# A change to a kernel

A Trainium2 kernel in Tile. Each change is traced through the code before it is run; then its result is given, and at the end why.

## The inputs

From the reference program:

~~~python
kernel_name = 'mk_gnn_preln_d1_gnn_r8_1a4c0d'
_drawn_inputs = setup_inputs
def setup_inputs(seed: int=0):
    np.random.seed(seed)
    _w = jnp.asarray
    def _rec_inputs():
        import jax
        import jax.numpy as jnp
        _gk = jax.random.key(seed)
        x = -0.0005121 + 1.001 * jax.random.normal(jax.random.fold_in(_gk, 1), (6250, 64), jnp.float32)
        _s = jax.random.randint(jax.random.fold_in(_gk, 2), (100000,), 0, 6250, jnp.int32)
        _d = jax.random.randint(jax.random.fold_in(_gk, 3), (100000,), 0, 6250, jnp.int32)
        _loop = jnp.arange(6250, dtype=jnp.int32)
        src = jnp.concatenate([_s, _d, _loop])
        dst = jnp.concatenate([_d, _s, _loop])
        _o = jnp.argsort(dst, stable=True)
        src = src[_o]
        dst = dst[_o]
        edge_attr_64 = -8.16379e-05 + 0.999858 * jax.random.normal(jax.random.fold_in(_gk, 12), (206250, 64), jnp.float32)
        return (x, src, dst, edge_attr_64)
    x, src, dst, edge_attr_64 = _rec_inputs()
    def _L0_gnn_setup():
        import jax, jax.numpy as jnp
        import numpy as np
        N_NODES = 6250
        N_EDGES = 200000
        HID = 64
        key = jax.random.key(seed)
        ks = jax.random.split(key, 8)
        node_feat = jax.random.normal(ks[0], (N_NODES, HID), dtype=jnp.float32)
        edge_feat = jax.random.normal(ks[1], (N_EDGES, HID), dtype=jnp.float32)
        src = jax.random.randint(ks[2], (N_EDGES,), 0, N_NODES, dtype=jnp.int32)
        dst = jax.random.randint(ks[3], (N_EDGES,), 0, N_NODES, dtype=jnp.int32)
        s1 = 1.0 / np.sqrt(HID)
        s2 = 1.0 / np.sqrt(2 * HID)
        W1 = jax.random.uniform(ks[4], (HID, 2 * HID), jnp.float32, -s1, s1)
        b1 = jax.random.uniform(ks[5], (2 * HID,), jnp.float32, -s1, s1)
        W2 = jax.random.uniform(ks[6], (2 * HID, HID), jnp.float32, -s2, s2)
        b2 = jax.random.uniform(ks[7], (HID,), jnp.float32, -s2, s2)
        return {'node_feat': node_feat, 'edge_feat': edge_feat, 'src': src, 'dst': dst, 'W1': W1, 'b1': b1, 'W2': W2, 'b2': b2}
    _L0_gnn_all = _L0_gnn_setup()
    _L0_gnn_in = {k: v for k, v in _L0_gnn_all.items() if k in ('W1', 'b1', 'W2', 'b2')}
    del _L0_gnn_all
    return {'x': x, 'src': src, 'dst': dst, 'edge_attr_64': edge_attr_64, 'L0_gnn_W1': _L0_gnn_in['W1'], 'L0_gnn_b1': _L0_gnn_in['b1'], 'L0_gnn_W2': _L0_gnn_in['W2'], 'L0_gnn_b2': _L0_gnn_in['b2']}
def setup_inputs(seed=0):
    import zlib
    import numpy as np
    out = dict(_drawn_inputs(seed))
    spreads = {}
    factors = {'L0_gnn_b1': 7.07, 'L0_gnn_b2': 3.761}
    for name, (base, spread) in spreads.items():
        noise = np.random.default_rng([zlib.crc32(name.encode()), seed]).standard_normal(out[name].shape)
        drawn = base * np.exp(spread * noise) if base else spread * noise
        out[name] = jnp.asarray(drawn.astype(out[name].dtype))
    for name, factor in factors.items():
        out[name] = (out[name] * factor).astype(out[name].dtype)
    return out
~~~

## The kernel

This version passes the check below. Parts that the changes do not touch are left out, as marked.

~~~python
import struct
from contextlib import ExitStack
import concourse.bass as bass
import concourse.tile as tile
from concourse import mybir
from concourse.bass import ds
from concourse.masks import make_identity
from concourse._compat import with_exitstack
F32 = mybir.dt.float32
BF16 = mybir.dt.bfloat16
I32 = mybir.dt.int32
I16 = mybir.dt.int16
# ... lines 13 to 16 left out
OP = mybir.AluOpType
AX = mybir.AxisListType
PSUM = bass.MemoryType.PSUM
P = 128
N = 6250
E = 206250
D = 64
# ... lines 24 to 26 left out
J = 8
G = -(-E // (P * J))
GN = 256
GB = 2
W = 42
CN = 42
JQ = 4
JP = 3
CT = JQ * JP
# ... lines 36 to 38 left out
WQ = 18
QP = 32
assert WQ <= QP and JQ * QP == 128 and QS[-1] + WQ == CN
WR = 64
WR_BITS = 6
ACOLS = N + W + WR
GP = 20
GA = G - GP
EA = GA * P * J
JL = 4
assert (E - (G - 1) * P * J) <= P * JL and J % JL == 0
HI = 49
LO_BITS = 7
DST_BITS = 13
V = 3
SLOTS = 127
NX = 14
BT = 84
BN = V * BT
NW = 23
SB = 3
ST = 6
STEPS = BT // ST
FRESH = 8
SC = ST * V
TURNS = (13, 8, 3)
# ... lines 65 to 67 left out
SECOND = (10, 11, 12, 13, 14, 15, 16)
PART = (0, 0, 12, 12, 24, 24, 36, 36, HI)
CHUNKS = ((9, 9), (11, 11), (13, 13))
FEATS = 6
FIRST_CHUNKS = ((13, 13), (14, 14), (14, 14))
# ... lines 73 to 78 stand in the diff
LAST_GROUPS = (1, 5)
LAYERS = {11: 2, 5: 2}
BY_VECTOR = 24
BTL = 56
PAIR = 2 * ST
WPC = 64
TILES = (NW - 1) * BT + BTL
NWIN = TILES - NX
NS = NWIN * V
IC = -(-NWIN // P)
# ... lines 89 to 91 left out
CV = CN // V
assert NC * CN == NS and BN % CN == 0 and CV * V == CN and NX == CV
RC = P // JQ
NT = -(-NC // RC)
L1 = 256
NR = GN * P * J // L1 // P
Q1 = 64
QA = Q1 + P
assert Q1 % 32 == 0 and Q1 + 96 <= GA < QA
# ... lines 101 to 104 left out
WE = 4
MARK = 0x4300
DIGIT_BITS = 0x4200
# ... lines 108 to 125 stand in the diff
def gnn_kernel(ctx: ExitStack, tc: tile.TileContext, x, src_t, dst_t, dst_g, edge, w1, b1, w2, b2, out):
    nc = tc.nc
    start = [b * BN - (NX * V if b > SB else 0) for b in range(NW)] + [NS]
    while start[-1] < N:
        start.append(min(start[-1] + BN, N))
# ... lines 131 to 135 left out
    def columns_of_block(b):
        return BN if b < NW - 1 else BTL * V
    def block_of(n):
        b = min(n // STEPS, NW - 1)
        return b, n - b * STEPS
    consts = ctx.enter_context(tc.tile_pool(name="consts", bufs=1))
    dram = ctx.enter_context(tc.tile_pool(name="dram", bufs=1, space=bass.MemoryType.DRAM))
    ps = ctx.enter_context(tc.tile_pool(name="ps", bufs=2, space=PSUM))
    work = ctx.enter_context(tc.tile_pool(name="work", bufs=2))
    small = ctx.enter_context(tc.tile_pool(name="small", bufs=1))
    table = dram.tile([HI * P, D], F32, name="table")
    packed = dram.tile([QA * P * J, 1], I32, name="packed")
    packed_1 = dram.tile([(Q1 + 1) * P * J, 1], I32, name="packed_1")
    agg = consts.tile([P, ACOLS], F32, name="sums")
    h2 = consts.tile([P, HI, 2 * D], F32R, name="h2")
    kq = consts.tile([P, 2, R, 2, 2], BF16, name="kq")
    kv = consts.tile([P, R, 2, 2], BF16, name="kv")
    hotb = consts.tile([P, HOTS, HT, (WS + WL) * A8], I32, name="hotb")
    late = ctx.enter_context(tc.tile_pool(name="late", bufs=1))
    pools = [tc.tile_pool(name=n, bufs=1, reuse_waits="tile") for n in ("lists", "other")]
# ... lines 156 to 169 stand in the diff
    nc.gpsimd.memset(xl[:, HI - 1, :], 0.0)
    thirds = [(0, 16), (16, 32), (32, HI)]
    def load_x(k, queue):
        h0, h1 = thirds[k]
        h1 = min(h1, HI - 1)
        queue.dma_start(xl[:, h0:h1, :], x[h0 * P:h1 * P, :].rearrange("(h l) d -> l h d", l=P))
# ... lines 176 to 180 left out
    starts = small.tile([1, NT * RC], F32, name="starts")
    nc.vector.memset(starts, 0.0)
    ones = consts.tile([P, P], F32, name="ones")
# ... lines 184 to 190 stand in the diff
    srcl = pr.tile([P, 2, P, J], I32, name="srcl")
    for part, z in ((srcl[Q1:Q1 + 32, 0], zero[Q1:Q1 + 32]), (srcl[96:, 1], zero[96:])):
# ... lines 193 to 199 stand in the diff
    nc.gpsimd.iota(iota_v, pattern=[[V, P]], base=-HW, channel_multiplier=0,
                   allow_small_or_imprecise_dtypes=True)
    nfirst = small.tile([P, IC], F32, name="nfirst")
    nc.gpsimd.iota(nfirst, pattern=[[HW, IC]], base=0, channel_multiplier=V,
# ... lines 204 to 208 left out
    iota = consts.tile([P, WR], F32, name="iota")
    nc.gpsimd.iota(iota, pattern=[[1, WR]], base=0, channel_multiplier=0,
# ... lines 211 to 218 left out
    for k, of in enumerate((1.0 - W, 0.5, WQ - 0.5)):
        nc.gpsimd.memset(edge_w[:, k:k + 1], of)
    needed = small.tile([1, GP], F32, name="needed")
    nc.gpsimd.iota(needed, pattern=[[31, GP]], base=NEED_P, channel_multiplier=0,
                   allow_small_or_imprecise_dtypes=True)
    begins_i = pr.tile([P, NC], I32, name="begins_i")
# ... lines 225 to 231 stand in the diff
    iota_q = small.tile([P, CQ], I16, name="iota_q")
    nc.gpsimd.iota(iota_q, pattern=[[CN, CQ]], base=CN - 1, channel_multiplier=0)
    select = consts.tile([P, W], F32, name="select")
    nc.gpsimd.memset(select, 1.0)
    for q in range(JQ):
# ... lines 237 to 241 left out
    below = small.tile([P, P], BF16, name="below")
    nc.gpsimd.affine_select(below, onesb, pattern=[[1, P]], compare_op=OP.is_gt, fill=0.0,
                            base=0, channel_multiplier=-1)
# ... lines 245 to 258 stand in the diff
    less = pr.tile([P, NR, P], BF16, tag="less", name="less")
    nc.vector.tensor_tensor(less, rest.unsqueeze(2).to_broadcast([P, NR, P]),
                            iota_v.unsqueeze(1).to_broadcast([P, NR, P]), op=OP.is_lt)
    pf = ps.tile([P, IC], F32, tag="po", name="pf", bufs=1)
    for c in range(NR):
        nc.tensor.matmul(pf, minus, from_hw[:, c, :IC], start=(c == 0), stop=False)
# ... lines 265 to 273 stand in the diff
    nhalf = small.tile([P, IC], F32, name="nhalf")
    nc.vector.tensor_scalar(nhalf, nfirst, -1.0, 0.5, op0=OP.mult, op1=OP.add)
    inside = small.tile([P, PC + 1], F32, name="inside")
# ... lines 277 to 289 left out
    first_i = small.tile([P, IC], I32, name="first_i")
    rows_of = {}
    def fetch_row(i):
        at = rows_at + i * L1 if i < 11 else squares_at + (i - 11) * L1
        rows_of[i] = agg[:, at:at + L1].bitcast(I32)
        gather(rows_of[i], dst_g.rearrange("q h (r k) -> (q h r) k", k=L1), row_i[:, i:i + 1])
    def seek(i0, n):
        for i in range(i0, i0 + n):
            nc.scalar.activation(agg[:, junk_at:junk_at + L1 // 2].bitcast(BF16), rows_of[i], AF.Sign,
                                 bias=nhalf[:, i:i + 1], accum_out=first[:, i, 1:2])
    def place(i0, n):
        to = first[:, i0:i0 + n, 0]
        nc.vector.scalar_tensor_tensor(to, first[:, i0:i0 + n, 1], -0.5, middle[:, i0:i0 + n],
                                       op0=OP.mult, op1=OP.add)
        nc.vector.tensor_tensor(first_i[:, i0:i0 + n], to, limit[:, i0:i0 + n], op=OP.min)
    rel = consts.tile([P, NT * RC, JQ, JP], BF16, name="rel")
    dst_p = consts.tile([P, GP, J], I32, name="dst_p")
    rel_p = dst_p.bitcast(F32)
    base_i = consts.tile([1, GP], I32, name="base_i")
    row2 = small.tile([P, GP], F32, name="row2")
    starts_i = small.tile([1, NC], I32, name="starts_i")
    cols = small.tile([P, NT + 1], F32, name="cols")
    cols_i = small.tile([P, NT], I32, name="cols_i")
# ... lines 313 to 320 left out
    def chunk_rows(c0, c1):
        px = known.pop(("s", c0))
        s = starts[:, c0:c1]
        nc.vector.tensor_scalar(s, px[:1, :c1 - c0], float(G * P * J - CE), None, op0=OP.min)
        nc.vector.tensor_copy(starts_i[:, c0:c1], s)
    def chunk_quarters(t0, t1):
        n = (t1 - t0) * RC
        assert n <= JP * RC
        quarters = late.tile([P, JP * RC, JQ], F32, tag="dstq", bufs=2, name="quarters")[0:1, :n]
        nc.vector.tensor_tensor(quarters, starts[:, t0 * RC:t1 * RC].unsqueeze(2).to_broadcast([1, n, JQ]),
                                row_e.unsqueeze(1).to_broadcast([1, n, JQ]), op=OP.add)
        known["q", t0] = quarters
    def chunk_columns(t0, t1, tag="po", bufs=1):
        px = ps.tile([P, NT + 1], F32, tag=tag, name="pcols", bufs=bufs)
        quarters = known.pop(("q", t0))
        rows = [(t, quarters[:, (t - t0) * RC:(t - t0 + 1) * RC, :]) for t in range(t0, t1)]
        if t0 == 0:
            rows.append((NT, row_n))
        for t, of in rows:
# ... lines 340 to 388 left out
    def load(u):
        for k in range(GB):
            load_chunk(u, k)
    hot_of = {}
    by_node = {}
# ... lines 394 to 402 left out
        at = (i * GB + c) * D
# ... lines 404 to 412 left out
        by_node[b] = spare["by_node"]
        nc.vector.tensor_copy(by_node[b][:, :n], bank[:, :n])
    def ring_runs(b, a, z):
        if b % 2 == 0:
            return [(a, z, a)]
        own = FRESH * SC
# ... lines 419 to 432 left out
    def tiles_of(g):
        return J if g < G - 1 else JL
    to_add = []
    done_at = [0] * G
    def add_sums():
        for g, pa in to_add:
            done_at[g] = max(made)
            to = agg[:, ds(bases.pop(g), W)]
# ... lines 441 to 448 left out
    def sum_group(g, tiles):
        b = g % GB
        pa = bank[:, 512 - GB * W:].rearrange("p (b w) -> p b w", b=GB)[:, b, :]
        hot = hot_g.pop(g)
# ... lines 453 to 470 left out
    def norm_mean(k):
        h0, h1 = thirds[k]
        nc.vector.tensor_reduce(mean[:, h0:h1], xh[:, h0:h1], AX.X, OP.add)
    def norm_center(k):
        h0, h1 = thirds[k]
        nc.vector.scalar_tensor_tensor(xh[:, h0:h1], wide(mean, h0, h1), -1.0 / D, xh[:, h0:h1], op0=OP.mult, op1=OP.add)
        part = agg[:, squares_at + h0 * D:squares_at + h1 * D].rearrange("p (h d) -> p h d", d=D)
        nc.scalar.activation(part, xh[:, h0:h1], AF.Square)
        squares[k] = part
    def norm_var(k):
        h0, h1 = thirds[k]
        nc.vector.tensor_reduce(var[:, h0:h1], squares.pop(k), AX.X, OP.add)
    def norm_root():
        nc.vector.tensor_scalar(var, var, 1.0 / D, EPS, op0=OP.mult, op1=OP.add)
        nc.scalar.activation(t, var, AF.Sqrt)
    def norm_scale():
# ... lines 487 to 489 left out
        nc.vector.tensor_scalar(t, t, -0.5, 1.5, op0=OP.mult, op1=OP.add)
        nc.vector.tensor_tensor(rs, rs, t, op=OP.mult)
    def norm_h(k):
        h0, h1 = thirds[k]
        nc.vector.scalar_tensor_tensor(xh[:, h0:h1], xh[:, h0:h1], 0.0, wide(rs, h0, h1), op0=OP.max, op1=OP.mult)
        nc.sync.dma_start(table.rearrange("(l h) d -> l h d", l=P)[:, h0:h1, :], xh[:, h0:h1])
    uppers = {}
    def split_upper(k):
        h0, h1 = thirds[k]
        at = squares_at + 4 * L1 + h0 * D
        upper = agg[:, at:at + (h1 - h0) * D].rearrange("p (h d) -> p h d", d=D)
        nc.vector.tensor_scalar(upper.bitcast(I32), xh[:, h0:h1].bitcast(I32), -4096, None, op0=OP.bitwise_and)
        nc.scalar.activation(h2[:, h0:h1, :D], upper, AF.Copy)
        uppers[k] = upper
    def split_lower(k):
        h0, h1 = thirds[k]
        nc.vector.tensor_tensor(h2[:, h0:h1, D:], xh[:, h0:h1], uppers.pop(k), op=OP.subtract)
    def clear(k, n):
        c = start[SB + 1]
        a, z = c + (ACOLS - c) * k // n, c + (ACOLS - c) * (k + 1) // n
        nc.scalar.activation(agg[:, a:z], zero.to_broadcast([P, z - a]), AF.Copy)
# ... lines 511 to 515 left out
    parts = [(0, Q1), (Q1, GA)]
    srcf = src.bitcast(F32)
    pts = {}
    def src_turn(k):
        a, z = parts[k]
        nc.scalar.activation(srcf[:, a * J:z * J], src[:, a * J:z * J], AF.Copy)
# ... lines 522 to 524 left out
    def src_copy(k):
        a, z = parts[k]
        nc.scalar.activation(srcl[:z - a, k], pts[k][:z - a].rearrange("q j p -> q p j"), AF.Copy)
# ... lines 528 to 537 left out
    nc.sync.dma_start(src[:, Q1 * J:], src_t[:, Q1 * J:GA * J])
    nc.sync.dma_start(dstn[:, 1], dst_rows[Q1:QA])
    norm_mean(1)
# ... lines 541 to 547 stand in the diff
    seek(0, 2)
    norm_var(0)
    place(0, 2)
    norm_center(2)
    norm_var(1)
    seek(2, 2)
# ... lines 554 to 556 left out
    seek(4, 3)
    nc.scalar.activation(row2, pe, AF.Copy)
    w1s = consts.tile([P, HID], F32, name="w1s")
    nc.sync.dma_start(w1s[:D, :], w1)
    nc.sync.dma_start(w1s[D:, :], w1)
    w2s = consts.tile([HID, D], F32, name="w2s")
# ... lines 563 to 565 left out
    b2s = consts.tile([NP, D], F32, name="b2s")
    nc.sync.dma_start(b2s, b2.partition_broadcast(NP))
    src_p = consts.tile([P, GP * J], I32, name="src_p")
    nc.sync.dma_start(src_p, src_t[:, GA * J:])
    nc.sync.dma_start(dst_p, dst_t.rearrange("p (g j) -> p g j", j=J)[:, GA:, :])
    for e in range(J // JL):
        part, of = slice(e * P * JL // J, (e + 1) * P * JL // J), slice((G - 1) * J + e * JL, (G - 1) * J + (e + 1) * JL)
        nc.sync.dma_start(src_p[part, (GP - 1) * J:(GP - 1) * J + JL], src_t[:P * JL // J, of])
        nc.sync.dma_start(dst_p[part, GP - 1, :JL], dst_t[:P * JL // J, of])
    src_copy(1)
    def table_rows(index, tmp):
        nc.vector.tensor_scalar(tmp, index, LO_BITS, None, op0=OP.logical_shift_right)
        nc.vector.tensor_scalar(index, index, P - 1, None, op0=OP.bitwise_and)
        nc.vector.scalar_tensor_tensor(index, index, float(HI), tmp, op0=OP.mult, op1=OP.add)
    def find_groups():
        nc.vector.tensor_scalar(base_i, row2[0:1, :], 0.0, float(N - 1), op0=OP.max, op1=OP.min)
        nc.vector.tensor_tensor(rel_p, dst_p, row2.unsqueeze(2).to_broadcast([P, GP, J]), op=OP.subtract)
    words_of = {}
    def fetch_words(i0, n, p, index):
        words_of[i0] = late.tile([P, 2, P], I32, name="words", bufs=2)
# ... lines 586 to 591 left out
    def unpack(i0, n, p, base, checked):
        words = words_of.pop(i0)[:p, :n]
        code = late.tile([P, 3, 2, 2, P], I16, name="code")
        both = code[:p, 0, :, :n]
# ... lines 596 to 602 stand in the diff
            nc.vector.tensor_scalar(both[:, 1], low, LO_BITS, (1 << DST_BITS - LO_BITS) - 1,
                                    op0=OP.logical_shift_right, op1=OP.bitwise_and)
            nc.vector.tensor_scalar(node, words, DST_BITS, None, op0=OP.logical_shift_right)
        def offsets():
            for i in range(n):
                nc.vector.tensor_scalar(near[:, i], node[:, i], base[:, i:i + 1], float(V),
                                        op0=OP.subtract, op1=OP.min)
            nc.vector.tensor_scalar(near, near, -1.0, 1.0, op0=OP.max, op1=OP.add)
        def inside_of():
            nc.vector.tensor_scalar(near, near, V, None, op0=OP.bitwise_and)
            nc.vector.tensor_scalar(other[:checked, :, :SLOTS], near[:checked, :, :SLOTS], 0.0, 0.0, op0=OP.is_gt,
                                    op1=OP.add, accum_out=inside[:checked, at_k:at_k + 1])
# ... lines 615 to 632 left out
    def turn_values(i, p):
        code = unpacked.pop(i)
# ... lines 635 to 638 left out
    def in_ring(cols):
        for a, z, col in cols:
            while a < z:
# ... lines 642 to 644 left out
    def key_copies(i, q, cols):
        pk = turned["k", i] if q == 0 else turned.pop(("k", i))
        for a, n, at in in_ring(cols):
            nc.scalar.activation(
                kq[:, q, at:at + n].rearrange("s i k o -> s (i k) o"),
                pk[:, q, a:a + n].rearrange("s i k -> s (i k)").unsqueeze(2).to_broadcast([P, 2 * n, 2]),
                AF.Copy)
    def value_powers(i, cols):
        pw = turned.pop(("v", i))
        for a, n, at in in_ring(cols):
            nc.scalar.activation(
                kv[:, at:at + n].rearrange("s i k o -> s (i k) o"),
                pw[:, a:a + n].rearrange("s i k -> s (i k)").unsqueeze(2).to_broadcast([P, 2 * n, 2]),
                AF.Copy)
# ... lines 659 to 664 left out
    def unpack_pair(i0):
        n = min(2, IC - i0)
        return unpack(i0, n, P, nfirst[:, i0:i0 + n], min(P, NWIN - i0 * P) if n == 1 else P)
# ... lines 668 to 696 left out
    def second_picks():
        flag, ends, prk = flags["flag"], flags["ends"], flags.pop("rank")
        fl = small.tile([P, 4, IC], F32, name="fl")
        rank, one = fl[:, 0, :], fl[:, 1, :]
        of = fl[:, 2:4, :].rearrange("p a i -> p i a")
        nc.vector.tensor_scalar(of[:, :, 0], nfirst, float(V), None, op0=OP.add)
        nc.vector.tensor_scalar(of[:, :, 1], ends[:, :IC], float(SLOTS), float(EA), op0=OP.add, op1=OP.min)
        nc.vector.tensor_scalar(one, nfirst, float(DUMP), None, op0=OP.subtract)
        nc.vector.scalar_tensor_tensor(rank, prk, 1.0, flag, op0=OP.add, op1=OP.mult)
        pick = late.tile([P, IC, NX], F32, tag="part", name="pick")
        nc.vector.tensor_tensor(pick, rank.unsqueeze(2).to_broadcast([P, IC, NX]),
                                iota[:, 1:NX + 1].unsqueeze(1).to_broadcast([P, IC, NX]), op=OP.is_equal)
        flags["pick"], flags["of"], flags["one"] = pick, of, one
    def second_words():
        pick, of, one = flags["pick"], flags["of"], flags["one"]
        pxn = ps.tile([P, 2 + NX], F32, tag="po", name="pxn", bufs=1)
        px, pn = pxn[:, :2], pxn[:, 2:]
        for i in range(IC):
            nc.tensor.matmul(px[:NX, :], pick[:, i, :], of[:, i, :], start=(i == 0), stop=(i == IC - 1))
# ... lines 716 to 718 left out
    def second_found():
        px, pn = flags.pop("found")
        second_i = small.tile([NX, 1], I32, name="second_i")
        nc.vector.tensor_copy(second_i, px[:NX, 1:2])
        nc.vector.tensor_scalar(second_b, px[:NX, 0:1], float(V), None, op0=OP.subtract)
        nc.vector.tensor_scalar(second_n, pn[:1, :], float(DUMP), float(DUMP), op0=OP.add, op1=OP.min)
        flags["i"] = second_i
    def second_fetch():
        queue.insert(0, (WORDS_US / 2, lambda: fetch_words(2 * PC, 1, NX, [flags.pop("i")[:, :]])))
# ... lines 728 to 731 left out
    def outside(k):
        over = ps.tile([P, 512], F32, tag="po", name="over", bufs=1)[:, :GP * J]
# ... lines 734 to 742 left out
    def limits():
        nc.vector.tensor_reduce(sums_of[:, 0:1], bad[:, :2], AX.X, OP.add)
        nc.vector.tensor_reduce(sums_of[:, 1:2], inside, AX.X, OP.add)
        nc.vector.tensor_reduce(sums_of[:, 2:3], bad[:, 2:], AX.X, OP.add)
# ... lines 747 to 751 left out
    odd_i = small.tile([1, 1], I32, name="odd_i")
    def limits_found():
        pb = known.pop("b")
        nc.vector.tensor_scalar(found[:, 0:1], pb[:1, 0:1], 0.0, None, op0=OP.is_gt)
        nc.vector.tensor_scalar(found[:, 1:2], pb[:1, 1:2], float(EA), None, op0=OP.not_equal)
        nc.vector.tensor_scalar(found[:, 2:3], pb[:1, 2:3], 2.0 * EA, None, op0=OP.not_equal)
# ... lines 758 to 764 stand in the diff
    def encode(k):
        c, n = k * EB % R, min(EB, TILES - k * EB)
        at = work.tile([P, EB, 2, A8], BF16, name="at", bufs=1)
        of = work.tile([P, EB, 2, WE], BF16, name="of", bufs=1)
        for to, iota_k, m, key in ((at, iota_a, A8, kq[:, 0]), (of, iota_w, WE, kq[:, 1])):
            nc.vector.tensor_tensor(
                to[:, :n].rearrange("s i k (m o) -> s (i k) m o", o=2),
# ... lines 772 to 774 left out
        pairs_of = of[:, :n].rearrange("s i k (m o) -> s (i k) m o", o=2)
        nc.vector.tensor_tensor(pairs_of, pairs_of, kv[:, c:c + n].rearrange("s i k o -> s (i k) o").unsqueeze(2)
                                .to_broadcast([P, 2 * n, WE // 2, 2]), op=OP.mult)
        codes[k] = at, of
    def rows_of_tiles(j):
        if j * HT >= TILES:
            return
        at, of = codes[j * HT // EB]
        o, n = j * HT % EB, min(HT, TILES - j * HT)
        hot = hotb[:, j % HOTS]
        for k, c, m in ((0, 0, WS), (1, WS * A8, WL)):
            nc.vector.tensor_tensor(
                hot[:SLOTS, :n, c:c + m * A8].rearrange("s i (w a) -> s i w a", a=A8),
                at[:SLOTS, o:o + n, k].unsqueeze(2).to_broadcast([SLOTS, n, m, A8]),
                of[:SLOTS, o:o + n, k, :m].unsqueeze(3).to_broadcast([SLOTS, n, m, A8]), op=OP.mult)
        hots[j] = hot.bitcast(F8)
    def count(n):
        t0 = (n - 1) * ST
        m = min(PAIR, TILES - t0)
        pc = ps.tile([P, 1024], F32, tag="pc", name="pc")
        for j in range(m):
            hot = hots[(t0 + j) // HT][:, (t0 + j) % HT]
            nc.tensor.matmul(pc[:, j * WPC:j * WPC + HI], hot[:, :P], hot[:, P:P + HI], start=True, stop=True)
        b, s = block_of(n - 1)
        own = HI - (BY_VECTOR if n == NSTEP - 1 else 0)
        of = pc.bitcast(U8).rearrange("p (m h k) -> p h m k", h=WPC, k=4)
# ... lines 801 to 807 stand in the diff
        if a == 0:
            pvs[b] = ps.tile([P, 512], F32, tag="pv", name="pv")[:, :columns_of_block(b)]
        c = ring_from(b)
        for h in range(a, z):
            nc.tensor.matmul(pvs[b], h2[:, h, :], ring[:, h, c:c + columns_of_block(b)], start=(h == 0), stop=(h == HI - 1))
    after = consts.tile([P, HI * D], F32, tag="x", name="after")
    XB = 4
    spare = {}
    at = [0]
    def cut(n):
        at[0] += n
        assert at[0] <= HI * D
        return after[:, at[0] - n:at[0]]
    kept = [(b, min(b + XB, NW), b // XB % 2) for b in range(0, NW, XB)] + [(NW, NB, 2)]
    xs = [cut(n * 2 * D)[:NP].rearrange("p (b k d) -> p b k d", b=n, k=2) for n in (XB, XB, NB - NW)]
# ... lines 823 to 825 left out
    spare["by_node"] = cut(BN // CN * D)
    tail = cut(NX * V)
    hids.append(spare["by_node"][:, :BN])
    hots_p = [cut(J * W) for _ in range(GB)]
    hids.append(hots_p[0][:, :BN])
    spare["hotp"] = [a.rearrange("p (j w) -> p j w", j=J) for a in hots_p]
    SECONDS = [(SB + 1) * STEPS + FRESH + 1 + 4 * k for k in range(-(-NX // 2))]
    def add_products(b):
        pv = pvs.pop(b)
        n = nodes(b)
        for a, z, c in at_columns(b, 0, n):
            to = agg[:, start[b] + a:start[b] + z]
            if b <= SB:
                nc.vector.tensor_copy(to, pv[:, c:c + z - a])
            else:
                nc.vector.tensor_tensor(to, to, pv[:, c:c + z - a], op=OP.add)
        if b == SB:
            for a, z, c in at_columns(b, n, n + NX * V):
                nc.vector.tensor_copy(tail[:, a - n:z - n], pv[:, c:c + z - a])
    def add_seconds(k):
        n = min(2, NX - k)
        node = nc.values_load_multi_w_load_instructions(
            second_n[0:1, k:k + n], engines=[mybir.EngineType.DVE], min_val=0, max_val=DUMP,
            skip_runtime_bounds_check_because="sums of a node's number and 0, at most DUMP by a min")[1]
        for j in range(n):
            to = agg[:, ds(node[j], V)]
            nc.vector.tensor_tensor(to, to, tail[:, (k + j) * V:(k + j + 1) * V], op=OP.add)
    def residual(g):
        b0, b1, slot = kept[g]
        assert all(b in stored for k in range(g) if kept[k][2] == slot for b in range(*kept[k][:2]))
        b = b0
        while b < b1:
            z = b + 1
            while z < b1 and pairs[z] == pairs[b]:
                z += 1
            to = xs[slot][:, b - b0:z - b0]
            if pairs[b] < NP:
                nc.vector.memset(to[pairs[b] // 64 * 64:], 0.0)
            nc.sync.dma_start(to[:pairs[b]], x[start[b]:start[z], :].rearrange("(b p k) d -> p b k d", p=pairs[b], k=2))
            b = z
    def add_b2(g):
        b0, b1, slot = kept[g]
        n = 2 * (b1 - b0)
        biased.update(range(b0, b1))
        to = xs[slot][:, :b1 - b0].rearrange("p b k d -> p (b k) d")
        nc.vector.tensor_tensor(to, to, b2s.unsqueeze(1).to_broadcast([NP, n, D]), op=OP.add)
# ... lines 872 to 874 left out
    def mlp_hidden(b, k=0):
        n = start[b + 1] - start[b]
        made[b >= NW] = start[b + 1]
# ... lines 878 to 881 left out
    def mlp_product(b, k=0):
        hid = outs[b]
        po = ps.tile([P, 2, D], F32, tag="pc" if k else "po", name="po", bufs=2 if k else 1)
# ... lines 885 to 887 left out
    def mlp_add(b):
        assert b in biased
        y = xs_of[b][:pairs[b]]
        nc.vector.tensor_tensor(y, outs.pop(b)[:pairs[b]], y, op=OP.add)
    def mlp_store(b):
# ... lines 893 to 898 stand in the diff
        rows = edge[g * P * J:g * P * J + P * n, :].rearrange("(p e j) d -> e p (j d)", e=J // n, j=n)
        for e in range(J // n):
            nc.sync.dma_start(parts_of[g][e * P * n // J:(e + 1) * P * n // J, :n].rearrange("p j d -> p (j d)"),
                              rows[e])
# ... lines 903 to 925 stand in the diff
    for i in range(7, IC):
        fetch_row(i)
    norm_scale()
    for f in unpack_pair(0):
        f()
    turn(0, P, columns(0))
    place(2, 5)
# ... lines 933 to 937 left out
    chunk_starts(0, 2 * RC, "pc", 2)
    encode(0)
    rows_of_tiles(0)
    chunk_rows(0, 2 * RC)
    chunk_quarters(0, 2)
    chunk_columns(0, 2, "pc", 2)
    seek(7, 4)
    pools[0].__exit__(None, None, None)
    ring = ctx.enter_context(pools[1]).tile([P, HI, (STEPS + FRESH) * SC], F32R, name="ring")
    def first_loads():
# ... lines 948 to 962 stand in the diff
        87: [lambda: chunk_starts(2 * RC, NC)],
        89: [lambda: chunk_rows(2 * RC, NC)],
        90: [lambda: chunk_quarters(2, NT)],
        93: [lambda: chunk_columns(2, NT)],
        95: [lambda: chunk_index(2, NT)],
        100: [lambda: outside(0), lambda: outside(1)],
        (NW - 1) * STEPS + 8: [limits],
        (NW - 1) * STEPS + 9: [limits_found],
    }
    for k, n in enumerate(CLEARS):
        before.setdefault(n, []).append(lambda k=k: clear(k, len(CLEARS)))
    for n in range(2 * RP):
        before.setdefault(106 + 14 * n, []).append(lambda n=n: inside_rel(n))
    for k in range(3):
        before.setdefault(SPLITS[k], []).append(lambda k=k: split_upper(k))
        before.setdefault(SPLITS[k] + 1, []).append(lambda k=k: split_lower(k))
    for n, f in zip(SECOND, (second_ends, second_flags, second_ranks, second_picks, second_words, second_found, second_fetch)):
        before.setdefault(n, []).append(f)
    def deadline(c):
        return c // EB * EB // ST - EB // ST + AHEAD - 1
    turns = {}
    tops = {}
    def encoded(n):
        return ((n - AHEAD) * ST // EB + 2) * EB
    def unpack_later(n, f):
        fs = []
        before.setdefault(n, []).append(lambda: fs.extend(f()))
        for k in range(4):
            before.setdefault(n + k, []).append(lambda k=k: fs[k]())
    def turn_later(n, i, p, cols):
        for k, f in TURN:
            (turns if f in "kv" else tops).setdefault(n + k, []).append(
                {"k": lambda: turn_keys(i, p), "v": lambda: turn_values(i, p), "0": lambda: key_copies(i, 0, cols),
                 "1": lambda: key_copies(i, 1, cols), "p": lambda: value_powers(i, cols)}[f])
    for i in range(1, IC):
        c0, c1 = columns(i)[0][2], columns(i)[-1][2] + columns(i)[-1][1] - columns(i)[-1][0]
# ... lines 999 to 1007 stand in the diff
    assert n + TURN[-1][0] <= deadline(SX)
    unpack_later(n - 4, lambda: unpack(2 * PC, 1, NX, second_b, NX))
    turn_later(n, 2 * PC, NX, [(0, NX, SX)])
    for t in range(1, NT):
        n = 78 + 14 * t
        before.setdefault(n, []).append(lambda t=t: t > 1 and queue.insert(0, (GATHER_US, lambda: fetch_dst(t))))
        n = 33 if t == 1 else 87 + 14 * t
        before.setdefault(n, []).append(lambda t=t: chunk_nodes(t))
        before.setdefault(n + 2 + (t > 1), []).append(lambda t=t: chunk_turn(t))
    def clock(n):
        return n * HEAD_US if n < STEPS else STEPS * HEAD_US + (n - STEPS) * STEP_US
    for g in range(len(kept)):
        n = 40 + 4 * g if g < 2 else 94 if kept[g][2] == 2 else XB * g * STEPS + 10
        before.setdefault(n, []).append(lambda g=g: residual(g))
        before.setdefault(min(n + 12, NSTEP - 1), []).append(lambda g=g: add_b2(g))
# ... lines 1023 to 1025 left out
    def at_step(step, f, *a):
        later.setdefault(step, []).append(lambda: f(*a))
    def mlp(m, n, late):
        for k, f in zip((0, late, late + 1, late + 2), (mlp_hidden, mlp_product, mlp_add, mlp_store)):
            at_step(n + k, f, m)
# ... lines 1031 to 1045 stand in the diff
            add_sums()
            for m in range(NW + 1, NB):
                if (start[m + 1] + 30) * (E / N) <= upto * P * J and m not in queued:
                    queued.add(m)
                    ready.append(m)
        at_step(n, f)
    assert len(PART) == FRESH + 1
    for n in range(NSTEP):
        b, s = block_of(n)
        for f in tops.get(n, []) + before.get(n, []):
# ... lines 1056 to 1058 left out
        if n % (HT // ST) == 0:
            rows_of_tiles(n // (HT // ST) + 1)
        if n % (EB // ST) == AHEAD and n // (EB // ST) * EB + EB < TILES:
            encode(n // (EB // ST) + 1)
        if b and 1 <= s < FRESH:
            products(b - 1, PART[s], PART[s + 1])
        if b and s == FRESH:
            add_products(b - 1)
            if b - 1 > SB:
                ready.append(b - 1)
# ... lines 1069 to 1072 left out
                ready[:0] = range(SB + 1)
        if s in LAYERS and ready:
            mlp(ready.pop(0), n, LAYERS[s])
# ... lines 1076 to 1082 stand in the diff
                add_later(n + 5)
# ... lines 1084 to 1089 stand in the diff
            f()
    add_sums()
    b = NW - 1
    take_sums(b)
    ends = [m for m in range(NW + 1, NB) if m not in queued and
            (start[m + 1] + 30) * (E / N) <= h_next * P * J] + ready
    queued.update(ends)
    pieces = [lambda: [chunk_place(u) for u in of_block[b]]]
    ends = sorted(ends + [m for m in range(NW, NB) if m not in queued])
    queued.update(ends)
# ... lines 1100 to 1110 stand in the diff
    assert all(m < NW for m in ends[:early])
    for m in ends[:early]:
        pieces += layers_of(0, m)
    pieces += [lambda g=g: last_group(g) for g in rest]
    pieces.append(add_sums)
# ... lines 1116 to 1127 left out
    for g in range(GA, G):
        assert done_at[g] <= 31 * (g - GA) + NEED_P, (g, done_at[g], 31 * (g - GA) + NEED_P)
    order.__exit__(None, None, None)
    odd = nc.values_load(odd_i, min_val=0, max_val=4)
    with tc.If(odd > 0):
        nc.vector.memset(agg, 0.0)
        firsts_of = hotb[:, 0].rearrange("p i w -> p (i w)")[:, :G].bitcast(F32)
        bases_of = hotb[0:1, 1].rearrange("p i w -> p (i w)")[:, :G]
        top = small.tile([P, 2, 2], F32, name="top")
        dst4 = [work.tile([P, P * J // 2], I32, tag="feat", bufs=FEATS, name="dst4") for _ in range(4)]
        for k in range(4):
            nc.sync.dma_start(dst4[k], dst_g[:, k // 2, k % 2 * (P * J // 2):(k % 2 + 1) * (P * J // 2)])
        wides = [work.tile([1, G], dt, tag="hotf", name="wides") for dt in (F32, I32)]
        for which in (OP.min, OP.max):
# ... lines 1142 to 1144 left out
            diag2 = work.tile([P, P, 2], F32, tag="pfeat", bufs=ROWS, name="diag2")
# ... lines 1146 to 1149 left out
            if which == OP.min:
                nc.vector.tensor_copy(firsts_of, pe2[:, :G])
                nc.vector.tensor_scalar(bases_of, firsts_of[0:1, :], 0.0, float(N - 1), op0=OP.max, op1=OP.min)
        nc.vector.tensor_tensor(wides[0], pe2[0:1, :G], firsts_of[0:1, :], op=OP.subtract)
        nc.vector.tensor_scalar(wides[1], wides[0], float(WR), None, op0=OP.add)
# ... lines 1155 to 1161 stand in the diff
            index = work.tile([P, J], I32, name="index", bufs=1)
            nc.sync.dma_start(index, src_t[:, ds(g * J, J)])
            index_hi = work.tile([P, J], I32, name="index_hi", bufs=1)
            table_rows(index, index_hi)
            dst_1 = work.tile([P, J], I32, name="dst_1", bufs=1)
            nc.sync.dma_start(dst_1, dst_t[:, ds(g * J, J)])
            left = work.tile([P, J], F32, name="left", bufs=1)
            nc.vector.tensor_tensor(left, dst_1, firsts_of[:, ds(g, 1)].to_broadcast([P, J]), op=OP.subtract)
            for j in range(J):
                gather(hsrc[:, j, :], table[:, :], index[:, j:j + 1])
            first_n = nc.values_load(bases_of[0:1, ds(g, 1)], engines=[mybir.EngineType.DVE],
# ... lines 1173 to 1179 stand in the diff
                pr2 = ps.tile([D, WR], F32, tag="po", name="pr2", bufs=1)
                for j in range(J):
                    nc.tensor.matmul(pr2, feat[:, j, :], hot[:, j, :], start=(j == 0), stop=False)
                    nc.tensor.matmul(pr2, hsrc[:, j, :], hot[:, j, :], start=False, stop=(j == J - 1))
                at_n = nc.s_assert_within(first_n + w * WR, 0, N + W - 1)
                nc.vector.tensor_tensor(agg[:D, ds(at_n, WR)], agg[:D, ds(at_n, WR)], pr2, op=OP.add)
# ... lines 1186 to 1192 left out
def kernel(x, src, dst, edge_attr_64, L0_gnn_W1, L0_gnn_b1, L0_gnn_W2, L0_gnn_b2):
# ... lines 1194 to 1197 left out
    src_t = np.full(G * P * J, N, src.dtype)
# ... lines 1199 to 1201 left out
    edge_p = np.zeros((G * P * J, D), edge.dtype)
    edge_p[:E] = edge
    def by_tiles(a):
        return np.ascontiguousarray(a[:G * P * J].reshape(G, P, J).transpose(1, 0, 2).reshape(P, G * J))
# ... lines 1206 to 1217 left out
    args = [nc.dram_tensor(f"in_{k}", a.shape, mybir.dt.from_np(a.dtype), kind="ExternalInput").ap()
            for k, a in arrays.items()]
    args.append(nc.dram_tensor("out_y", (N, D), F32, kind="ExternalOutput").ap())
# ... lines 1221 to 1224 left out
~~~

## The check

Each version is built for the chip and then run in the instruction-level simulator with its race detector on. The run must end, and the outputs must be finite and agree with the reference within bounds. A version can fail by a data race, a semaphore race, a deadlock, NaN or inf, wrong values, a read of memory that it has not written, or a refusal by the build. The simulator fills memory that was never written with NaN and refuses most reads of bytes that still belong to an earlier tile. Tile gives a tile its slot at its first write; tiles of one tag take their slots in the order in which the code first writes them, while other ready work may be reordered; a deadlock over slots is found when the kernel is built.

## Change 1, to the kernel above

~~~diff
--- before.py
+++ after.py
@@ -73,6 +73,7 @@
 FIRST_HOT_AT = (11, 12, 14)
 LAST_CHUNKS = ((5, 5), (9, 9))
 HOT_AT = (3, 6, 10)
+LAST_HOT_AT = (3, 6)
 TAKE = 0
 PLACE = 3
 GROUPS = (1, 3)
@@ -108,18 +109,19 @@
 ONE = 0x3c
 TOP = 0x60
 HOTS = 3
-ROWS = 3
+ROWS = 2
 EB = 36
 HT = 18
 R = 7 * EB
 assert EB % HT == 0 and HT % ST == 0 and 32 * WS == P and 32 * WL >= HI and STEPS % 2 == 0 and FRESH % 2 == 0
 HEAD_US = 1.7
 STEP_US = 1.04
-GATHER_US = 2.0
+GATHER_US = 1.3
 WORDS_US = 1.7
 LAND_US = 4.0
 NEED_P = N - 31 * GP - 6
 OPENING_US = 8.0
+QUIET_GATHERS = 7
 def four_bytes(byte):
     return struct.unpack("<f", bytes([byte] * 4))[0]
 @with_exitstack
@@ -156,14 +158,14 @@
     pr = pools[0].__enter__()
     order = tc.manual_schedule()
     order.__enter__()
-    firsts_i = small.tile([P, NR], I32, name="firsts_i")
+    firsts_i = pr.tile([P, NR], I32, name="firsts_i")
     nc.sync.dma_start(firsts_i.unsqueeze(2), dst_g.rearrange("q h (r k) -> q (h r) k", k=L1)[:, :, 0:1])
     src = pr.tile([P, GA * J], I32, name="src")
     dstn = pr.tile([P, 2, P * J], I32, name="dstn")
     dst_rows = dst_g.rearrange("q h k -> (q h) k")
     nc.scalar.dma_start(src[:, :Q1 * J], src_t[:, :Q1 * J])
     nc.sync.dma_start(dstn[:Q1 + 1, 0], dst_rows[:Q1 + 1])
-    firstp_i = small.tile([1, GP + GA % 2], I32, name="firstp_i")
+    firstp_i = pr.tile([1, GP + GA % 2], I32, name="firstp_i")
     nc.scalar.dma_start(firstp_i.rearrange("o (q h k) -> o q h k", h=2, k=1),
                         dst_g[GA // 2:G // 2, :, 0:1].unsqueeze(0))
     xl = consts.tile([P, HI, D], F32, tag="x", name="xl")
@@ -184,7 +186,7 @@
     nc.vector.memset(ones, 1.0)
     onesb = small.tile([P, P], BF16, name="onesb")
     nc.vector.memset(onesb, 1.0)
-    minus = small.tile([P, P], BF16, name="minus")
+    minus = pr.tile([P, P], BF16, name="minus")
     nc.vector.memset(minus, -1.0)
     root = small.tile([P, 1], F32, name="root")
     nc.scalar.activation(root, zero, AF.Sqrt)
@@ -193,7 +195,7 @@
         nc.scalar.activation(part.rearrange("q p j -> q (p j)"), z.to_broadcast([32, P * J]), AF.Copy,
                              bias=float(FAR << DST_BITS))
     HW = V * P
-    iota_hw = small.tile([P, IC + 1], F32, name="iota_hw")
+    iota_hw = pr.tile([P, IC + 1], F32, name="iota_hw")
     nc.gpsimd.iota(iota_hw, pattern=[[HW, IC + 1]], base=0, channel_multiplier=0,
                    allow_small_or_imprecise_dtypes=True)
     iota_v = pr.tile([P, P], F32, name="iota_v")
@@ -225,7 +227,7 @@
     nc.gpsimd.iota(begins_i, pattern=[[CV, NC]], base=P, channel_multiplier=-1)
     row_e = small.tile([1, JQ], F32, name="row_e")
     nc.gpsimd.iota(row_e, pattern=[[CQ, JQ]], base=0, channel_multiplier=0, allow_small_or_imprecise_dtypes=True)
-    row_n = small.tile([1, RC, JQ], F32, name="row_n")
+    row_n = pr.tile([1, RC, JQ], F32, name="row_n")
     for q in range(JQ):
         nc.gpsimd.iota(row_n[:, :, q], pattern=[[CN, RC]], base=QS[q], channel_multiplier=0,
                        allow_small_or_imprecise_dtypes=True)
@@ -245,14 +247,14 @@
     squares_at, rows_at, junk_at = 0, HI * D, ACOLS - L1 // 2
     stat_at = rows_at + 11 * L1
     assert stat_at + 4 * HI <= junk_at
-    firsts = small.tile([P, NR], F32, name="firsts")
+    firsts = pr.tile([P, NR], F32, name="firsts")
     nc.vector.tensor_copy(firsts, firsts_i)
     from_hw = pr.tile([P, NR, IC + 1], BF16, name="from_hw")
     nc.vector.tensor_tensor(from_hw, firsts.unsqueeze(2).to_broadcast([P, NR, IC + 1]),
                             iota_hw.unsqueeze(1).to_broadcast([P, NR, IC + 1]), op=OP.is_ge)
-    n_hw = small.tile([P, NR], F32, name="n_hw")
+    n_hw = pr.tile([P, NR], F32, name="n_hw")
     nc.vector.tensor_reduce(n_hw, from_hw, AX.X, OP.add)
-    rest = small.tile([P, NR], F32, name="rest")
+    rest = pr.tile([P, NR], F32, name="rest")
     nc.vector.scalar_tensor_tensor(rest, n_hw, -float(HW), firsts, op0=OP.mult, op1=OP.add)
     in_hw = pr.tile([P, NR, IC], BF16, name="in_hw")
     nc.vector.tensor_tensor(in_hw, from_hw[:, :, :IC], from_hw[:, :, 1:], op=OP.subtract)
@@ -265,9 +267,9 @@
         nc.tensor.matmul(pf, less[:, c, :], in_hw[:, c, :], start=False, stop=(c == NR - 1))
     bank = ps.tile([P, 512], F32, name="bank", bufs=1)
     nc.vector.memset(bank, 0.0)
-    row = small.tile([P, IC], F32, name="row")
+    row = pr.tile([P, IC], F32, name="row")
     nc.vector.tensor_scalar(row, pf, float(P * NR - 1), 0.0, op0=OP.add, op1=OP.max)
-    row_i = small.tile([P, IC], I32, name="row_i")
+    row_i = pr.tile([P, IC], I32, name="row_i")
     nc.vector.tensor_copy(row_i, row)
     middle = small.tile([P, IC], F32, name="middle")
     nc.vector.tensor_scalar(middle, row, float(L1), float(L1 // 2), op0=OP.mult, op1=OP.add)
@@ -541,7 +543,7 @@
     norm_center(0)
     norm_center(1)
     norm_mean(2)
-    firstp = small.tile([1, GP], F32, name="firstp")
+    firstp = pr.tile([1, GP], F32, name="firstp")
     nc.vector.tensor_copy(firstp, firstp_i[:, GA % 2:])
     pe = ps.tile([P, GP], F32, tag="po", name="pe", bufs=1)
     nc.tensor.matmul(pe, ones[0:1, :], firstp, start=True, stop=True)
@@ -596,7 +598,7 @@
         low = words.bitcast(I16).rearrange("p i (s o) -> p i s o", o=2)[..., 0]
         node = late.tile([P, 2, P], I32, name="node")[:p, :n]
         near = late.tile([P, 2, P], I16, name="near")[:p, :n]
-        other = late.tile([P, 2, P], I16, name="other")[:p, :n]
+        other = node.bitcast(I16)
         at_k = (i0 + 1) // 2
         def fields():
             nc.vector.tensor_scalar(both[:, 0], low, P - 1, None, op0=OP.bitwise_and)
@@ -758,7 +760,7 @@
         nc.vector.tensor_reduce(found[:, 4:5], found[:, :4], AX.X, OP.add)
         nc.vector.tensor_copy(odd_i, found[:, 4:5])
     made = [0, 0]
-    NSTEP = -(-TILES // ST)
+    NSTEP = -(-TILES // PAIR) * 2
     codes = {}
     hots = {}
     AHEAD = 2
@@ -801,7 +803,9 @@
         for u, v, c in ring_runs(b, s * SC, s * SC + m * V):
             to = ring[:, :, c:c + v - u].rearrange("p h (m k) -> p h m k", k=V)
             u, v = u // V - s * ST, v // V - s * ST
-            nc.scalar.activation(to[:, :own], of[:, :own, u:v, :V], AF.Copy)
+            cuts = [0, PART[3], own] if s == STEPS - 2 else [0, own]
+            for h0, h1 in zip(cuts, cuts[1:]):
+                nc.scalar.activation(to[:, h0:h1], of[:, h0:h1, u:v, :V], AF.Copy)
             if own < HI:
                 nc.vector.tensor_copy(to[:, own:], of[:, own:HI, u:v, :V])
     def products(b, a, z):
@@ -893,6 +897,7 @@
         stored.add(b)
         nc.sync.dma_start(out[start[b]:start[b + 1], :].rearrange("(p k) d -> p k d", k=2), xs_of[b][:pairs[b]])
     parts_of = {}
+    rows_of_h = {}
     def load_h(g):
         parts_of[g] = work.tile([P, J, D], F32, name="pfeat", bufs=ROWS)
         n = tiles_of(g)
@@ -903,23 +908,35 @@
     queue = []
     pool = [0.0]
     def fetch_h(g):
-        if g not in parts_of:
-            load_h(g)
+        if g >= G:
+            return
+        rows_of_h[g] = work.tile([P, J, D], F32, name="hrows", bufs=ROWS)
         for j in range(tiles_of(g)):
             queue.append((GATHER_US, lambda j=j: gather(
-                parts_of[g][:, j, :], table[:, :], src_p[:, (g - GA) * J + j:(g - GA) * J + j + 1], OP.add)))
+                rows_of_h[g][:, j, :], table[:, :], src_p[:, (g - GA) * J + j:(g - GA) * J + j + 1])))
         queue.append((0.0, lambda: fetched.setdefault(g, pool[0])))
     fetched = {}
+    left = [1e9]
     def pool_until(us):
-        while queue and pool[0] <= us:
+        while queue and pool[0] <= us and (left[0] > 0 or queue[0][0] == 0.0):
             cost, f = queue.pop(0)
             pool[0] += cost
+            left[0] -= cost > 0.0
             f()
+    def open_gathers(b):
+        nc.gpsimd.tensor_copy(root[0:1], by_node[b][0:1, 0:1])
+        left[0] = QUIET_GATHERS
+        pool[0] = max(pool[0], clock((b + 1) * STEPS) + LAND_US)
+    def add_rows(g):
+        n = tiles_of(g)
+        to = parts_of[g][:, :n]
+        nc.vector.tensor_tensor(to, to, rows_of_h.pop(g)[:, :n], op=OP.add)
+        fetch_h(g + ROWS)
     def features_h(g):
         read_bases(g, 1)
         sum_group(g, parts_of.pop(g))
         if g + ROWS < G:
-            fetch_h(g + ROWS)
+            load_h(g + ROWS)
     fetch_pair(0)
     for g in range(GA, GA + 2):
         load_h(g)
@@ -948,15 +965,13 @@
         src_hi = late.tile([P, GP * J], I32, tag="part", name="src_hi")
         table_rows(src_p, src_hi)
         load(0)
-        for g in range(GA + 2, GA + ROWS):
-            load_h(g)
     before = {
         1: [lambda: norm_h(0), lambda: chunk_index(0, 2), lambda: fetch_dst(0), lambda: fetch_dst(1)],
         2: [lambda: norm_h(1), lambda: norm_h(2), lambda: [fetch_h(g) for g in range(GA, GA + ROWS)]],
         3: [first_loads, lambda: seek(11, 2)],
         4: [lambda: load(1)],
-        5: [lambda: seek(13, 2), lambda: load(2)],
-        6: [lambda: place(7, 8)],
+        5: [lambda: seek(13, IC - 13), lambda: load(2)],
+        6: [lambda: place(7, IC - 7)],
         8: [lambda: chunk_nodes(0)],
         9: [lambda: chunk_turn(0)],
         16: [find_groups],
@@ -999,9 +1014,10 @@
         n = min((n for n in range(deadline(c0) + 1 - TURN[-1][0]) if n % STEPS in (TURNS if i > 2 else (2,)) and c1 - R <= encoded(n)),
                 key=lambda n: (i > 2 and TURNS.index(n % STEPS), -n))
         if i > 1 and i % 2 == 0:
-            before.setdefault(max(n - 20, 3), []).append(lambda i=i: i > 2 and queue.insert(
+            k = 9 if i > 2 else 4
+            before.setdefault(max(n - k - 16, 3), []).append(lambda i=i: i > 2 and queue.insert(
                 0, (WORDS_US * 2, lambda: fetch_pair(i))))
-            unpack_later(n - 4, lambda i=i: unpack_pair(i))
+            unpack_later(n - k, lambda i=i: unpack_pair(i))
         assert n <= (NW - 1) * STEPS + 7
         turn_later(n, i, P, columns(i))
     n = 23
@@ -1031,15 +1047,16 @@
     for b in range(NW):
         n = b * STEPS
         for u, at_c, at_h in zip(of_block[b], FIRST_CHUNKS if b == 0 else CHUNKS if b < NW - 1 else LAST_CHUNKS,
-                                 HOT_AT if b else FIRST_HOT_AT):
+                                 FIRST_HOT_AT if b == 0 else HOT_AT if b < NW - 1 else LAST_HOT_AT):
             at_step(n + at_h, chunk_hot, u)
             for c in range(units[u][2]):
                 at_step(n + at_c[c], chunk_sum, u, c)
         if b < NW - 1:
             at_step(n + STEPS + TAKE, take_sums, b)
+            at_step(n + STEPS + TAKE, open_gathers, b)
             for u in of_block[b]:
                 at_step(n + STEPS + PLACE, chunk_place, u)
-    h_next = GA
+    h_next = added = GA
     def add_later(n):
         upto = h_next
         def f():
@@ -1076,7 +1093,10 @@
         for f in later.pop(n, []) + turns.pop(n, []):
             f()
         if n >= 3:
-            if s in (GROUPS if b < NW - 1 else LAST_GROUPS) and h_next < G and fetched.get(h_next, 1e9) + LAND_US <= clock(n + 2):
+            if added in parts_of and fetched.get(added, 1e9) + LAND_US <= clock(n):
+                add_rows(added)
+                added += 1
+            if s in (GROUPS if b < NW - 1 else LAST_GROUPS) and h_next < added:
                 group_hot(h_next)
                 at_step(n + 2, features_h, h_next)
                 h_next += 1
@@ -1084,6 +1104,7 @@
             if n == 3:
                 pool[0] = clock(n - 1) + OPENING_US
             pool_until(clock(n) + LAND_US)
+    left[0] = 1e9
     pool_until(2 * NSTEP * STEP_US)
     for n in sorted(later):
         for f in later[n]:
@@ -1100,11 +1121,17 @@
     rest = range(h_next, G)
     for g in rest[:GB]:
         group_hot(g)
+    for g in range(added, min(h_next + ROWS, G)):
+        add_rows(g)
+        pool_until(1e9)
     def last_group(g):
         add_sums()
         if g >= h_next + GB:
             group_hot(g)
         features_h(g)
+        if g + ROWS < G:
+            add_rows(g + ROWS)
+            pool_until(1e9)
     def layers_of(k, m):
         return [lambda: mlp_hidden(m, k % 3), lambda: mlp_product(m, k % 3), lambda: [mlp_add(m), mlp_store(m)]]
     early = len([m for m in ends if m < NW])
@@ -1155,7 +1182,7 @@
         nc.vector.tensor_scalar(wides[1], wides[1], WR_BITS, None, op0=OP.arith_shift_right)
         with tc.For_i(0, G, 1) as g:
             feat = work.tile([P, J, D], F32, tag="pfeat", bufs=ROWS, name="feat2")
-            hsrc = work.tile([P, J, D], F32, tag="pfeat", bufs=ROWS, name="hsrc")
+            hsrc = work.tile([P, J, D], F32, tag="hrows", bufs=ROWS, name="hsrc")
             nc.sync.dma_start(feat.rearrange("p j d -> p (j d)"),
                               edge.rearrange("(g p j) d -> g p (j d)", p=P, j=J)[ds(g, 1), :, :]
                               .rearrange("o p f -> (o p) f"))
@@ -1173,7 +1200,7 @@
                                      min_val=0, max_val=N - 1)
             more = nc.values_load(wides[1][0:1, ds(g, 1)], min_val=0, max_val=N // WR + 1)
             with tc.For_i(0, more, 1) as w:
-                hot = work.tile([P, J, WR], F32, tag="pfeat", bufs=ROWS, name="hotr")
+                hot = work.tile([P, J, WR], F32, tag="hrows", bufs=ROWS, name="hotr")
                 nc.vector.tensor_tensor(hot, left.unsqueeze(2).to_broadcast([P, J, WR]),
                                         iota.unsqueeze(1).to_broadcast([P, J, WR]), op=OP.is_equal)
                 nc.vector.tensor_scalar(left, left, float(WR), None, op0=OP.subtract)
~~~

### Trace

1. Hunks in order.
- Constants: `LAST_HOT_AT`, `ROWS` 3 to 2 (tags `pfeat`, new `hrows`), `GATHER_US`, `QUIET_GATHERS`.
- `firsts_i`, `firstp_i`, `minus`, `iota_hw`, `row_n`, `firsts`, `n_hw`, `rest`, `row`, `row_i`, `firstp` move from `small` to `pr`.
- `other` becomes a view of `node`; `NSTEP` is rounded to pairs; the ring copy at `STEPS - 2` is cut in two.
- `fetch_h` gathers plainly into `rows_of_h`; `add_rows`, `open_gathers` and the budget `left` are new.
- `seek`/`place` counts, unpack offset `k`, schedule of hots and groups, tail, and the fallback's tags.

2. Constants. TILES = 22*84+56 = 1904. 1904/6 rounds up to 318; 1904/12 rounds up to 159, times 2 is 318, so NSTEP is unchanged. NWIN = 1890, IC = 15, hence `IC - 13` = 2 and `IC - 7` = 8, as before. `LAST_HOT_AT` holds the values `HOT_AT` gave the first two units, and `LAST_CHUNKS` already limits that zip to two.

3. Do moved tiles outlive `pools[0].__exit__`? `row_i` is read by `fetch_row`, last called for 7..14 before the exit. `row_n` is read only under `if t0 == 0`; `chunk_columns(0, 2, ...)` precedes the exit and the later call has t0 = 2. `minus` and `iota_hw` feed `pf` and `from_hw`; `firstp` feeds `pe`; `row` feeds `middle`; `rest` feeds `less`. All printed readers come before the exit. Left-out readers cannot be judged.

4. Space. `pfeat` loses 2048 B, `hrows` adds 4096 B: +2048. `small` gives back 32+96+256+64+512+32+32+32+64+64+96 = 1280 B with 32 B rounding, and `other` 512 B. The net is +256 B per partition outside the lists/ring overlay. `pr` grows by 1280 B; `ring` is 49*22*18*4 = 77616 B. Whether `lists` or `ring` sets the overlay, and the total, cannot be formed from the printed lines. The risk is small growth, not a shown overflow.

5. `other = node.bitcast(I16)`. node is [p, n, 128] I32, the view [p, n, 256] I16, and `other[:checked, :, :SLOTS]` is inside it. Is node still wanted? `offsets` reads node into `near` before `inside_of` writes the view. Both are on the Vector engine, and Tile orders the same-tile overwrite with a wait. The stage in the left-out lines is not shown; the printed consumer of node is finished.

6. Ring copy. STEPS - 2 = 12, cuts are [0, 12, 49]: both ranges together equal the old `:own`. At the last count the block step is below 12, so own = 25 is not cut. Same bytes, same PSUM source, same ScalarE.

7. Gathers and slots. `fetch_h(182)` and `fetch_h(183)` create two `hrows` tiles; the first write of each is a queued gather. `add_rows(182)` reads the first, then calls `fetch_h(184)`, whose first write is emitted after that read. `load_h(182)` and `load_h(183)` take both `pfeat` slots; `load_h(184)` follows `sum_group(182)`. Middle trip: `added in parts_of` makes `add_rows(190)` wait in Python for `features_h(188)`. Every slot therefore waits on instructions already emitted, which leaves no slot cycle. Last group: 4 gathers, `add_rows` takes `[:, :4]`, and `load_h` fills those four tiles. All eight columns are written for full groups. The adder is VectorE on F32 SBUF operands, legal; the gather needs no accumulate now, so the ordering hazard between edge load and accumulating DMA disappears and the add waits on both DMAs.

8. `open_gathers(b)`. It is appended after `take_sums(b)` at the same step, so `by_node[b]` is written first. GPSIMD reads SBUF and writes `root[0:1]`, previously written by ScalarE; both tiles are SBUF, as the Trainium skill's GPSIMD page demands by denying it PSUM. The next `take_sums` write waits for this read through Tile. `clock` exists by the first call at step 14.

9. Can the budget starve a fetch and leave `words_of.pop` without an entry? For i > 2 the insert is at n - 25 and unpack at n - 9. With n mod 14 = 13, 8 or 3 the insert is at 2, 11 or 6, and the next opening is 12, 3 or 8 steps later, below 16. An inserted item is at the queue head. At an opening pool[0] is at most the new time, and `pool_until(clock(n) + LAND_US)` compares equal, so it issues that step. Seven gathers cost 9.1 us, one fetch among them 3.4; a block lasts 14.56 us, so the pool never stays ahead.

10. `fetch_dst(t)` is inserted at 78+14t, for example 106, and read at 115; the opening at 112 lies between. It would go ahead of a pair inserted at step 86 or so only if that pair were still waiting. Pairs near it have n = 111, 153 (columns 128i+14 under the deadline), inserted at 86 and 128; dst inserted at 106 or 120 goes out by the opening at 112 or 126, so neither jumps ahead of dst inserted at 106, 120 or 134. A pair delayed behind one dst goes out two steps after opening. `second_fetch` is inserted at 16: the budget opened at 14 was 7, of which one or two are spent, so it runs then, before unpack at 19.

11. `code` has one buffer. Turn of i = 5 falls at 97 at the latest, unpack of pair 6 at 111 - 9 = 102. Does a reader of the old `code` come after 102? The readers are `turn_keys` and `turn_values`; key copies and powers read PSUM `turned`. `TURN` is not printed, so an offset of 5 or more for k or v would break this; nothing printed shows it. This stays open.

12. `words` has two buffers: pair 4 is unpacked at about 60, pair 6 fetched from 86. Pair 8 is fetched from 128. No overlap.

13. Tail. `left[0] = 1e9`, then `pool_until(661)` from about 340 drains at most 16 gathers. With H = h_next, parts_of holds H and H+1, and `added` is H to H+2. `range(added, H+2)` finds rows and parts for each, and each call flushes the fetch two further. `last_group(H)` loads H+2, then `add_rows(H+2)` finds rows fetched. For g+2 = G the guard skips; `fetch_h` returns for g >= G. The following `features_h(g)` always sees parts already added.

14. Assertion `done_at[g] <= 31*(g-GA)+NEED_P`. Supply is about 12 gathers before step 14, then 22*7 = 154, less about 10 inserts, against 156 needed. Most groups finish in the loop; nodes beyond NS are gated by `upto`: made is at most 31.03*upto - 30, against 31g - 18. Blocks under NW reach 5670, below 5686 at g = 184. It holds.

15. Fallback: `hsrc` and `hotr` share two `hrows` slots, one each while both live; `feat2` has `pfeat` alone. Sizes are all 2048 B. It fits.

16. Weighing: no certain fault is found. Open points are 256 B of space and the hidden `TURN` offsets against one `code` buffer. The riskiest new access is the gather into a reused `hrows` slot, closed by `fetch_h(g + ROWS)` following the add in `add_rows`. Forecast: the version passes.

Verdict before the run: it passes the check (chance of passing: 76 in 100).

### Result

The version passed the check. It also gave the right result on a Trainium2 chip.

## Why change 1 passed

A near version deadlocked:

~~~text
DeadlockException: Deadlock detected!
Tile hotr_8706 (needed by I-8707, InstTensorTensor from kernel.py::1195) is waiting for a slot of tag 'pfeat' of pool 'work' (bufs=2); all of that tag's slots are held by feat2_8633, hsrc_8634.
If the tiles on a line above must be live at the same time, raise bufs= for their tag or give some of them another tag.
  line 1239, in kernel: with tile.TileContext(nc) as tc:
~~~

From that version to this one (the hunks that bear on the fault; 10 others are left out):

~~~diff
--- before.py
+++ after.py
@@ -1174,5 +1183,5 @@
         with tc.For_i(0, G, 1) as g:
             feat = work.tile([P, J, D], F32, tag="pfeat", bufs=ROWS, name="feat2")
-            hsrc = work.tile([P, J, D], F32, tag="pfeat", bufs=ROWS, name="hsrc")
+            hsrc = work.tile([P, J, D], F32, tag="hrows", bufs=ROWS, name="hsrc")
             nc.sync.dma_start(feat.rearrange("p j d -> p (j d)"),
                               edge.rearrange("(g p j) d -> g p (j d)", p=P, j=J)[ds(g, 1), :, :]
@@ -1192,5 +1201,5 @@
             more = nc.values_load(wides[1][0:1, ds(g, 1)], min_val=0, max_val=N // WR + 1)
             with tc.For_i(0, more, 1) as w:
-                hot = work.tile([P, J, WR], F32, tag="pfeat", bufs=ROWS, name="hotr")
+                hot = work.tile([P, J, WR], F32, tag="hrows", bufs=ROWS, name="hotr")
                 nc.vector.tensor_tensor(hot, left.unsqueeze(2).to_broadcast([P, J, WR]),
                                         iota.unsqueeze(1).to_broadcast([P, J, WR]), op=OP.is_equal)
~~~

The fragile place is the fallback under `tc.If(odd > 0)`, built even if no run takes it. The change cuts `ROWS` to 2. In the kernel before it, `feat2`, `hsrc` and `hotr` fitted tag `pfeat` with three slots. All three must live together: the inner `tc.For_i(0, more, 1)` writes a new `hot` each trip, while its matmuls still read `feat[:, j, :]` and `hsrc[:, j, :]`, loaded once outside.

The near version left both `hsrc` and `hot` on `tag="pfeat"` with two slots. Its message names exactly that: `hotr_8706` waits for a slot held by `feat2_8633` and `hsrc_8634`. Neither holder can be released before the matmuls that need `hotr`, so the wait has no end.

Here `hsrc` and `hot` carry `tag="hrows"`, also two slots. The inner loop then needs one `pfeat` slot and two `hrows` slots. The main path's `rows_of_h` tiles share `hrows`, but their last readers, the adds in `add_rows`, are emitted before the fallback.

The deciding rule, that tiles live at once need as many slots in their tag, comes from the message. The counts come from the code. Whether the fallback's arithmetic is right is not run in what is shown.

The trace in hindsight. The forecast was right. Step 15 decided it, in one line: `hsrc` and `hotr` take the two `hrows` slots. It found the live set but not that three tiles in two `pfeat` slots would deadlock, and step 16 named the gather into `hrows` as riskiest instead.

Step 15 is false in "`feat2` has `pfeat` alone": `diag2` also uses `tag="pfeat"`, before the loop, and is 128*2*4 = 1024 B.

The other numbers recount: 318 steps, 1280 B returned, net 256 B, 156 gathers.

Steps 3, 5 and 11 rested partly on left-out lines. The pass settles the 256 B of space, and that the hidden `TURN` offsets and the single `code` buffer cause no failure in these runs.

To carry over. When a change lowers the `bufs` of a shared tag, count the tiles of that tag that are live together in every user of it, including a fallback under `tc.If` and tiles held across an inner `For_i`, because the build checks that branch too.
